# A change to a kernel

A Trainium2 kernel in raw Bass. Each change is traced through the code before it is run; then its result is given, and at the end why.

## The inputs

From the reference program:

~~~python
kernel_name = 'mk_sandwich_d1_jaxref_r8_d1a82f'
~~~

The reference program's inputs, by name, type and shape:

~~~text
L0_attn_x: float32 [8, 512, 128]
L0_attn_Wq: float32 [128, 128]
L0_attn_Wk1: float32 [128, 128]
L0_attn_Wk2: float32 [128, 128]
L0_attn_Wv: float32 [128, 128]
L0_attn_Wo: float32 [128, 128]
L0_attn_lambda_logit: float32 [16]
L0_ffn_gate_w: float32 [8, 128]
L0_ffn_w1: float32 [8, 128, 352]
L0_ffn_w2: float32 [8, 352, 128]
L0_ffn_w3: float32 [8, 128, 352]
L0_ffn_sw1: float32 [128, 192]
L0_ffn_sw2: float32 [192, 128]
L0_ffn_sw3: float32 [128, 192]
~~~

## The kernel

This version passes the check below. Parts that the changes do not touch are left out, as marked.

~~~python
import concourse.bass as bass
from concourse import mybir
from contextlib import ExitStack
def diff_attention_moe_layer(nc, x, Wq, Wk1, Wk2, Wv, Wo, lam, gate_w, w1, w2, w3, sw1, sw2, sw3, out):
    fp32, bf16 = mybir.dt.float32, mybir.dt.bfloat16
    ALU, ACT, AX = mybir.AluOpType, mybir.ActivationFunctionType, mybir.AxisListType
    B, T, D = x.shape
    P = 128
    H = lam.shape[0]
    HD = D // H
    NJ = T // P
    G = 4
    NG = H // G
    STEPS = NJ * NG
    SLOTS = STEPS * G
    E, _, HID = w1.shape
    SH = sw1.shape[1]
    SCALE = float(HD) ** -0.5
    EPS = 1e-5
    PARTS = 3
    KR = PARTS * PARTS * HD
    RING = 3
    groups = [[(0, P), (P, SH - P)]] + [[(0, P), (P, P), (2 * P, HID - 2 * P)] for _ in range(E)]
    items = [(e, c, rows) for e, ch in enumerate(groups) for c, (_, rows) in enumerate(ch)]
# ... lines 25 to 31 stand in the diff
    for s in range(FIRST_SLOT, LAST_SLOT + 1):
        k = len(item_at)
        if k < NI and acc * (NI - 1) >= k * span:
            item_at[s] = k
        acc += weight(s)
# ... lines 37 to 44 stand in the diff
    ctx = ExitStack()
    with ctx:
        def sb(name, shape, dt=fp32):
            return ctx.enter_context(nc.sbuf_tensor(name, shape, dt))
        def bank(name):
            return ctx.enter_context(nc.psum_tensor(name, [P, 512], fp32))
        def sem(name):
# ... lines 52 to 57 stand in the diff
        w2s = sb("w2s", [P, NI, P])
        gact = sb("gact", [P, 2, 3, T])
        th, prod = sb("th", [P, 2, T]), sb("prod", [P, 2, T])
        n2T_new, n2T = sb("n2T_new", [P, T]), sb("n2T", [P, T])
        x1_new, x1 = sb("x1_new", [P, NJ, D]), sb("x1", [P, NJ, D])
        yacc, yexp = sb("yacc", [P, NJ, D]), sb("yexp", [P, 2, NJ, D])
        xin, n1T, xres = sb("xin", [P, NJ, D]), sb("n1T", [P, T]), sb("xres", [P, NJ, D])
# ... lines 65 to 71 stand in the diff
        identb, maskb = sb("identb", [P, P], bf16), sb("maskb", [P, P], bf16)
        maskf = sb("maskf", [P, P])
        nlam = sb("nlam", [P, H])
# ... lines 75 to 81 stand in the diff
        mv = {k: sb(f"mv_{k}", [P, NJ, 2]) for k in kinds}
        ve = {k: sb(f"ve_{k}", [P, NJ]) for k in kinds}
        rstd = {k: sb(f"rstd_{k}", [P, NJ]) for k in kinds}
        lg, sc, se = sb("lg", [P, NJ, E]), sb("sc", [P, NJ, E]), sb("se", [P, NJ])
        m8, lmx = sb("m8", [P, NJ, 8]), sb("lmx", [P, NJ])
        gtv, eqv, cum, comb = sb("gtv", [P, NJ, E]), sb("eqv", [P, NJ, E]), sb("cum", [P, NJ, E]), sb("comb", [P, NJ, E])
        cgt, keep = sb("cgt", [P, NJ]), sb("keep", [P, NJ, E])
        fence_cell, xres_cell = sb("fence_cell", [P, 1]), sb("xres_cell", [P, 1])
        wload = xT[:, 0:2, :].rearrange("p a b -> p (a b)")
        S = [bank(f"S{i}") for i in range(RING)]
# ... lines 92 to 99 stand in the diff
        qf_mono p_mono y_mono g_mono""".split()
        q = {n: sem(n) for n in names}
        stack_loaded = [sem(f"stack_loaded{g}") for g in range(NG)]
        q.update({f"stack_loaded{g}": s for g, s in enumerate(stack_loaded)})
        class Tally:
            def __init__(self, eng, rings=()):
                self.eng, self.n = eng, {}
                for name, depth in rings:
                    self.n[name] = -depth
            def next(self, name, k=1):
                self.n[name] = self.n.get(name, 0) + k
                return self.n[name]
            def wait(self, name, k=1):
                v = self.next(name, k)
                if v > 0:
                    self.eng.wait_ge(q[name], v)
            def rebase(self):
                for name, v in self.n.items():
                    if v > 0:
                        self.eng.wait_ge(q[name], v)
                        self.eng.sem_inc(q[name], -v)
# ... lines 121 to 129 stand in the diff
            with eng.Fori(1, B - 1) as b:
                f(b, True, True, True)
            f(B - 1, True, True, False)
# ... lines 133 to 138 stand in the diff
        @block.sync
        def _(sp):
            t = Tally(sp)
            def store_parts_and_stack(wait_free):
                for m in range(3):
                    t.wait("parts_ready")
                    for i in range(PARTS):
                        sp.dma_start(scratch[m, i].rearrange("d h t -> h d t"),
                                     parts[:, m, i, :]).then_inc(q["parts_stored"], 16)
                t.wait("parts_stored", 16 * 3 * PARTS)
                sp.sem_inc(q["parts_free"], 1)
                for g in range(NG):
                    if wait_free:
                        t.wait("stack_free")
# ... lines 153 to 167 left out
            load_rows(xin, 0).then_inc(q["ld_x"], 16)
            for i, w in enumerate((Wq, Wk1, Wk2, Wv, Wo)):
                sp.dma_start(wload[:, i * P:(i + 1) * P], w).then_inc(q["ld_w"], 16)
            sp.dma_start(wload[0:E, 5 * P:6 * P], gate_w).then_inc(q["ld_w"], 16)
            load_rows(xres, 0).then_inc(q["ld_xres"], 16)
            store_parts_and_stack(False)
            def body(b, attn, prev, nxt):
                if nxt:
                    t.wait("xin_free")
                    load_rows(xin, b + 1).then_inc(q["ld_x"], 16)
                if prev and attn:
                    t.wait("xres_free")
                    load_rows(xres, b).then_inc(q["ld_xres"], 16)
                if nxt:
                    t.wait("stack_in_use")
# ... lines 183 to 192 left out
        def _(pool):
            t = Tally(pool)
            gp = nc.gpsimd
            pool.sem_inc(q["out_stored"], 16)
            def chain(ins):
                ins.then_inc(q["pool_chain"], 1)
                t.wait("pool_chain")
            def wait_mono(name, value):
                pool.wait_ge(q[name], value)
                pool.sem_inc(q["pool_chain"], 1)
                t.wait("pool_chain")
            def inv_sqrt(kind, cols, done):
# ... lines 205 to 207 left out
                gp.tensor_tensor(rstd[kind][:, cols], ve[kind][:, cols], half[:, 0:n], ALU.pow).then_inc(done, 1)
# ... lines 209 to 215 left out
            gp.memset(w1s[:], 0.0)
            chain(gp.memset(w3s[:], 0.0))
            for src, sh, dst in ((w1, sw1, w1s), (w3, sw3, w3s)):
                flat = dst[:, 2:, :].rearrange("p (e c) n -> p e (c n)", e=E)
                pool.dma_start(flat[:, :, 0:HID], src.rearrange("e d h -> d e h")).then_inc(q["ld_ffn"], 16)
                pool.dma_start(dst[:, 0:2, :].rearrange("p c n -> p (c n)")[:, 0:SH], sh).then_inc(q["ld_ffn"], 16)
            w2e = w2s[:, 2:, :].rearrange("p (e c) n -> p e c n", e=E)
            for e, ch in enumerate(groups):
                src = sw2 if e == 0 else w2[e - 1]
                for c, (h0, rows) in enumerate(ch):
# ... lines 226 to 251 stand in the diff
                        e, c, rows = items[k]
                        pool.wait_ge(q["p_mono"], pb + (k + 1))
                        chain(gp.tensor_tensor(th[:, k % 2, :], th[:, k % 2, :], prod[:, k % 2, :], ALU.mult))
                        gp.tensor_tensor(gact[:, e % 2, c, :], th[:, k % 2, :], prod[:, k % 2, :],
                                         ALU.add).then_inc(q["g_mono"], 1)
                    if prev and s in comb_at:
                        e = comb_at[s]
                        wait_mono("y_mono", y + (y_index(attn, prev, e) + 1))
                        if e == 0:
                            t.wait("out_stored", 16)
                            gp.tensor_scalar(yacc[:, :, :], yexp[:, 0, :, :], 1.0, 0.0, ALU.mult,
                                             ALU.add).then_inc(q["acc_done"], 1)
# ... lines 264 to 307 stand in the diff
            t.rebase()
            def exps(n, i, last):
                par, N = n % 2, P * (n // NG + 1)
                f = first_fill[n] + i * len(fills(n))
                for mats in fills(n):
                    t.wait("nm_ready")
                    for c, m in enumerate(mats):
                        ins = nc.scalar.activation(ex[:, par, m, i, 0:N], S[f % RING][:, c * N:(c + 1) * N],
                                                   ACT.Exp, bias=nm[:, par, i, m:m + 1], scale=1.0,
                                                   accum_out=Z[:, par, m, i:i + 1])
                    ins.then_inc(q["last_exps"] if last and f >= FILLS - RING else q["s_free"], 1)
                    f += 1
            def evac_x(n, i):
                N = P * (n // NG + 1)
                evac(xT[:, i, 0:N], TB[:, 0:N]).then_inc(q["t_evac"], 1)
            def body(b, attn, prev, nxt):
# ... lines 324 to 363 stand in the diff
                                             lg[:, :, :].rearrange("p a b -> p (a b)"),
                                             ACT.Exp).then_inc(q["gexp_ready"], 1)
                t.rebase()
            bodies(act, body)
        @block.vector
        def _(dve):
            t = Tally(dve)
            v = nc.vector
            def chain(ins):
                ins.then_inc(q["dve_chain"], 1)
                t.wait("dve_chain")
            def note(ins):
                ins.then_inc(q["dve_chain"], 1)
                return t.next("dve_chain")
            def after(mark):
                dve.wait_ge(q["dve_chain"], mark)
# ... lines 380 to 392 left out
            def fence():
                chain(v.memset(fence_cell[:, :], 0.0))
# ... lines 395 to 405 left out
            chain(v.tensor_scalar(nlam[:, :], nlam[:, :], 1.0, None, ALU.add))
            chain(v.reciprocal(nlam[:, :], nlam[:, :]))
            chain(v.tensor_scalar(nlam[:, :], nlam[:, :], -1.0, None, ALU.mult))
            t.rebase()
            def row_max(n, i):
                par, N = n % 2, P * (n // NG + 1)
                f = first_fill[n] + i * len(fills(n))
                for mats in fills(n):
                    t.wait("s_full")
                    v.tensor_reduce(nm[:, par, i, mats[0]:mats[-1] + 1],
# ... lines 416 to 467 stand in the diff
            def router_exp():
                fence()
# ... lines 470 to 477 stand in the diff
                chain(v.reciprocal(se[:, :], se[:, :]))
                chain(v.tensor_tensor(sc[:, :, :], sc[:, :, :], se[:, :].unsqueeze(2).broadcast_to([P, NJ, E]), ALU.mult))
                for j in range(NJ):
                    m = note(v.max(m8[:, j, :], sc[:, j, :]))
                after(m)
                second = m8[:, :, 1:2].broadcast_to([P, NJ, E])
                v.tensor_tensor(gtv[:, :, :], sc[:, :, :], second, ALU.is_gt)
                v.tensor_tensor(cgt[:, :], m8[:, :, 0], m8[:, :, 1], ALU.is_gt)
                m = note(v.tensor_tensor(eqv[:, :, :], sc[:, :, :], second, ALU.is_equal))
# ... lines 487 to 491 left out
                chain(v.tensor_tensor_scan(cum[:, :, :].rearrange(flat), keep[:, :, :].rearrange(flat),
                                           comb[:, :, :].rearrange(flat), 0.0, ALU.mult, ALU.add))
                chain(v.scalar_tensor_tensor(out=eqv[:, :, :].rearrange(flat), in0=cum[:, :, :].rearrange(flat),
                                             scalar=2.0, in1=eqv[:, :, :].rearrange(flat),
                                             op0=ALU.is_le, op1=ALU.mult))
                chain(v.tensor_tensor(gtv[:, :, :], gtv[:, :, :], eqv[:, :, :], ALU.add))
                chain(v.tensor_tensor(comb[:, :, :], gtv[:, :, :], sc[:, :, :], ALU.mult))
            def body(b, attn, prev, nxt):
# ... lines 500 to 511 stand in the diff
                        if e >= 2:
                            dve.wait_ge(q["acc_done"], e - 1)
                        dst = yexp[:, e % 2, :, :]
                        src = YB[:, :].rearrange("p (j d) -> p j d", j=NJ)
                        if e == 0:
                            v.tensor_copy(dst, src).then_inc(q["y_mono"], 1)
# ... lines 518 to 550 stand in the diff
                        t.next("acc_done", NE)
                        stats("out", [yacc[:, j, :] for j in range(NJ)], range(NJ))
                    if prev and s == FINAL_APPLY:
                        t.wait("rs_out")
                        for j in range(NJ):
                            m = note(normalise(yacc[:, j, :], yacc[:, j, :], "out", j))
                        after(m)
                        v.tensor_tensor(yacc[:, :, :], yacc[:, :, :], x1[:, :, :],
                                        ALU.add).then_inc(q["out_ready"], 1)
# ... lines 560 to 562 left out
        def _(pe):
            t = Tally(pe, [("t_evac", 1), ("s_free", RING)])
            mm, tr = nc.tensor.matmul, nc.tensor.transpose
            def t_fill_wait():
                t.wait("t_evac")
            def t_fill_keep():
                pe.wait_ge(q["t_evac"], t.n["t_evac"] + 1)
            pe.wait_ge(q["ld_w"], 6 * 16)
            pe.wait_ge(q["pe_setup"], 1)
            t_fill_wait()
            for i in range(4):
                last = tr(TB[:, i * P:(i + 1) * P], wload[:, i * P:(i + 1) * P], ident[:, :])
            last.then_inc(q["t_full"], 1)
            t_fill_wait()
# ... lines 577 to 601 stand in the diff
                N = P * (j + 1)
                f = first_fill[n] + i * len(fills(n))
                for mats in fills(n):
                    t.wait("s_free")
                    for c, m in enumerate(mats):
                        first = mm(S[f % RING][:, c * N:(c + 1) * N], stacks[0][:, h, j * P:(j + 1) * P],
                                   stacks[1 + m][:, h, 0:N], start=True, stop=False)
                        if signal:
                            first.then_inc(q[signal], 1)
                            signal = None
                        last = mm(S[f % RING][:, (c + 1) * N - P:(c + 1) * N], identb[:, :], maskb[:, :],
# ... lines 613 to 623 stand in the diff
            def values(n):
                j, g = n // NG, n % NG
                t_fill_keep()
                for c in range(j + 1):
                    for i in range(G):
                        last = mm(OB[32 * i:32 * i + 32, g * P:(g + 1) * P], vpad[:, c, G * g + i, :],
                                  xT[:, i, c * P:(c + 1) * P], start=(c == 0), stop=(c == j))
                if g == NG - 1:
                    last.then_inc(q["o_full"], 1)
            def body(b, attn, prev, nxt):
                pb, yb = p_base(b), y_base(b)
                yn = 0
                def y_wait():
                    nonlocal yn
                    first = isinstance(b, int) and b == 0 and yn == 0
                    if not first:
                        pe.wait_ge(q["y_mono"], yb + yn)
                    yn += 1
# ... lines 642 to 687 stand in the diff
                        pe.wait_ge(q["g_mono"], pb + (last_item[e] + 1))
                        for j in range(NJ):
                            for c, (_, rows) in enumerate(groups[e]):
                                k = last_item[e] - len(groups[e]) + 1 + c
# ... lines 692 to 714 stand in the diff
            bodies(pe, body)
_INS = ['L0_attn_x', 'L0_attn_Wq', 'L0_attn_Wk1', 'L0_attn_Wk2', 'L0_attn_Wv', 'L0_attn_Wo', 'L0_attn_lambda_logit',
        'L0_ffn_gate_w', 'L0_ffn_w1', 'L0_ffn_w2', 'L0_ffn_w3', 'L0_ffn_sw1', 'L0_ffn_sw2', 'L0_ffn_sw3']
# ... lines 718 to 733 left out
~~~

## The check

Each version is built for the chip and then run in the instruction-level simulator with its race detector on. The run must end, and the outputs must be finite and agree with the reference within bounds. A version can fail by a data race, a semaphore race, a deadlock, NaN or inf, wrong values, a read of memory that it has not written, or a refusal by the build. The simulator fills memory that was never written with NaN and refuses most reads of bytes that still belong to an earlier tile.

## Change 1, to the kernel above

~~~diff
--- before.py
+++ after.py
@@ -25,7 +25,7 @@
     NI = len(items)
     last_item = {e: k for k, (e, _, _) in enumerate(items)}
     NE = len(groups)
-    FIRST_SLOT, LAST_SLOT = 18, 56
+    FIRST_SLOT, LAST_SLOT = 16, 55
     weight = lambda s: s // (G * NG) + 1
     span = sum(weight(s) for s in range(FIRST_SLOT, LAST_SLOT))
     item_at, acc = {}, 0
@@ -37,8 +37,12 @@
     assert len(item_at) == NI
     slot_of = {k: s for s, k in item_at.items()}
     gate_at = {slot_of[k] + 1: k for k in range(NI)}
-    down_at = {slot_of[last_item[e]] + 2: e for e in range(NE)}
-    comb_at = {slot_of[last_item[e]] + 3: e for e in range(NE)}
+    DOWN_LAG = 3
+    down_at = {slot_of[last_item[e]] + DOWN_LAG: e for e in range(NE)}
+    comb_at = {slot_of[last_item[e]] + DOWN_LAG + 1: e for e in range(NE)}
+    V_SLOT = 7
+    N1_SLOT, QK_SLOTS, SPLIT_SLOTS = 8, (9, 11, 13), (14, 19, 24)
+    STATS_SLOT, APPLY_SLOT = 2, 5
     FINAL_STATS, FINAL_APPLY = 61, 63
     assert max(comb_at) < FINAL_STATS
     scratch = nc.dram_tensor("qk_parts", (3, PARTS, HD, H, T), bf16).ap()
@@ -52,6 +56,7 @@
             return ctx.enter_context(nc.semaphore(name))
         stacks = [sb(n, [KR, H, T], bf16) for n in ("q_stack", "k1_stack", "k2_stack")]
         ex = sb("ex", [P, 2, 2, G, T])
+        xb = sb("xb", [P, G, T])
         xT = sb("xT", [P, G, T])
         vpad = sb("vpad", [P, NJ, H, 32])
         w1s, w3s = sb("w1s", [P, NI, P]), sb("w3s", [P, NI, P])
@@ -65,7 +70,8 @@
         qf = sb("qf", [P, 3, T])
         parts = sb("parts", [P, 3, PARTS, T], bf16)
         osb = sb("osb", [P, NG, P])
-        on, onT, ao, n2 = sb("on", [P, H, HD]), sb("onT", [P, P]), sb("ao", [P, D]), sb("n2", [P, D])
+        on = sb("on", [P, H, HD])
+        ao, n2, onT = (osb[:, i, :] for i in range(3))
         wT = sb("wT", [P, 5, P])
         gT = sb("gT", [P, E])
         ident = sb("ident", [P, P])
@@ -75,7 +81,7 @@
         nm = sb("nm", [P, 2, G, 2])
         Z = sb("Z", [P, 2, 2, G])
         rz, cz, nc_ = sb("rz", [P, G]), sb("cz", [P, G]), sb("negc", [P, G])
-        zg, den, rden, sab = sb("zg", [P, G]), sb("den", [P, H]), sb("rden", [P, H]), sb("sab", [P, G])
+        zg, den, rden, sab = sb("zg", [P, 2, G]), sb("den", [P, H]), sb("rden", [P, H]), sb("sab", [P, G])
         half = sb("half", [P, 4])
         kinds = ("in", "att", "x1", "out")
         bst = {k: sb(f"bst_{k}", [P, NJ, 6]) for k in kinds}
@@ -92,8 +98,8 @@
         TB, OB, H1B, H3B, YB = bank("TB"), bank("OB"), bank("H1B"), bank("H3B"), bank("YB")
         names = """
         ld_w ld_ffn ld_x ld_xres ld_lam pool_consts lam_exp
-        s_full s_free nm_ready last_exps x_ready e_free t_full t_evac t1_full
-        o_full o_evac on_ready y_full h1_full h3_full h1c_ready acc_done n2t_ready n2_ready
+        s_full s_free nm_ready last_exps x_ready t_full t_evac
+        proj_full proj_evac o_full o_evac  y_full h1_full h3_full h1c_ready acc_done n2t_ready n2_ready
         st_in st_att st_x1 st_out rs_in rs_att rs_x1 rs_out n1_ready xin_free xres_free
         parts_ready parts_stored parts_free stack_in_use stack_free logits_ready gexp_ready
         out_ready out_stored dve_chain pool_chain pe_setup
@@ -121,9 +127,9 @@
                     self.n[name] = min(v, 0)
         def p_base(b):
             return NI * (b - 1)
-        Y_BODY = NE + 2 * NJ
+        Y_BODY = NE + 5 * NJ
         def y_base(b):
-            return 0 if isinstance(b, int) and b == 0 else b * Y_BODY - (NE + 2)
+            return 0 if isinstance(b, int) and b == 0 else b * Y_BODY - (NE + 5 + 1)
         block = ctx.enter_context(nc.Block())
         def bodies(eng, f):
             f(0, True, False, True)
@@ -133,6 +139,16 @@
             f(B, False, True, False)
         def fills(n):
             return [[0, 1]] if n // NG <= 1 else [[0], [1]]
+        def x_buffer(m, attn):
+            return xb if attn or m < STEPS - 1 else ex[:, m % 2, 0, :, :]
+        def lagged(n, i, attn, prev):
+            m, h = (n - 1, 0) if i == G - 1 else (n - 2, i + 1)
+            return m % STEPS, h, attn if m >= 0 else prev
+        def h_banks(k, attn):
+            return (H1B, H3B) if attn or k % 2 == 0 else (S[0], S[1])
+        def logits_here(n, i, attn, prev):
+            return n % NG == 0 and i == 0 and (prev if n <= NG else attn)
+        TAIL_FILLS = ((2, 0), (2, 1), (2, 2), (3, 3))
         FILLS = sum(G * len(fills(n)) for n in range(STEPS))
         assert FILLS % RING == 0
         first_fill = [sum(G * len(fills(m)) for m in range(n)) for n in range(STEPS)]
@@ -226,26 +242,26 @@
                     dst = w2s[0:rows, c, :] if e == 0 else w2e[0:rows, e - 1, c, :]
                     pool.dma_start(dst, src[h0:h0 + rows, :]).then_inc(q["ld_ffn"], 16)
             inv_sqrt("in", slice(0, NJ), q["rs_in"])
-            def split(b, free):
+            def split(b, m, free):
                 if free:
                     t.wait("parts_free")
-                for m in range(3):
-                    wait_mono("qf_mono", 3 * b + (m + 1))
-                    chain(gp.tensor_scalar(parts[:, m, 0, :], qf[:, m, :], 1.0, 0.0, ALU.mult, ALU.add))
-                    chain(gp.tensor_tensor(qf[:, m, :], qf[:, m, :], parts[:, m, 0, :], ALU.subtract))
-                    chain(gp.tensor_scalar(parts[:, m, 1, :], qf[:, m, :], 1.0, 0.0, ALU.mult, ALU.add))
-                    gp.tensor_tensor(parts[:, m, 2, :], qf[:, m, :], parts[:, m, 1, :],
-                                     ALU.subtract).then_inc(q["parts_ready"], 1)
-            split(0, False)
+                wait_mono("qf_mono", 3 * b + (m + 1))
+                chain(gp.tensor_scalar(parts[:, m, 0, :], qf[:, m, :], 1.0, 0.0, ALU.mult, ALU.add))
+                chain(gp.tensor_tensor(qf[:, m, :], qf[:, m, :], parts[:, m, 0, :], ALU.subtract))
+                chain(gp.tensor_scalar(parts[:, m, 1, :], qf[:, m, :], 1.0, 0.0, ALU.mult, ALU.add))
+                gp.tensor_tensor(parts[:, m, 2, :], qf[:, m, :], parts[:, m, 1, :],
+                                 ALU.subtract).then_inc(q["parts_ready"], 1)
+            for m in range(3):
+                split(0, m, False)
             t.rebase()
             def body(b, attn, prev, nxt):
                 y, pb = y_base(b), p_base(b)
                 for s in range(SLOTS):
                     n, i = s // G, s % G
                     tail = (attn or n < NG) and (prev or n >= NG)
-                    if tail and n % NG == 2 and i == 1:
+                    if tail and n % NG == 2 and i == 3:
                         inv_sqrt("att", slice(0, 1), q["rs_att"])
-                    if tail and n % NG == 3 and i == 0:
+                    if tail and n % NG == 3 and i == 1:
                         inv_sqrt("x1", slice(0, 1), q["rs_x1"])
                     if prev and s in gate_at:
                         k = gate_at[s]
@@ -264,44 +280,50 @@
                         else:
                             gp.tensor_tensor(yacc[:, :, :], yacc[:, :, :], yexp[:, e % 2, :, :],
                                              ALU.add).then_inc(q["acc_done"], 1)
-                    if nxt and n == 6 and i == 1:
+                    if nxt and s == STATS_SLOT:
                         inv_sqrt("in", slice(0, NJ), q["rs_in"])
-                    if nxt and n == 9 and i == 1:
-                        split(b + 1, True)
+                    if nxt and s in SPLIT_SLOTS:
+                        m = SPLIT_SLOTS.index(s)
+                        split(b + 1, m, m == 0)
                     if prev and s == FINAL_STATS:
                         inv_sqrt("out", slice(0, NJ), q["rs_out"])
                 t.rebase()
             def y_index(attn, prev, e):
-                s_e = slot_of[last_item[e]] + 2
+                s_e = slot_of[last_item[e]] + DOWN_LAG
                 count = e
                 for s in range(s_e + 1):
                     n, i = s // G, s % G
                     tail = (attn or n < NG) and (prev or n >= NG)
-                    count += tail and (n % NG, i) in ((2, 1), (3, 3))
+                    count += (tail and (n % NG, i) in TAIL_FILLS) + logits_here(n, i, attn, prev)
                 return count
             bodies(pool, body)
             pool.wait_ge(q["out_stored"], 16)
         @block.scalar
         def _(act):
-            t = Tally(act, [("e_free", 2)])
+            t = Tally(act)
             act.dma_start(nlam[:, :], lam.partition_broadcast(P)).then_inc(q["ld_lam"], 16)
             act.wait_ge(q["ld_lam"], 16)
             nc.scalar.activation(nlam[:, :], nlam[:, :], ACT.Exp, scale=-1.0).then_inc(q["lam_exp"], 1)
             act.wait_ge(q["pool_consts"], 1)
             nc.scalar.copy(identb[:, :], ident[:, :])
             nc.scalar.copy(maskb[:, :], maskf[:, :]).then_inc(q["pe_setup"], 1)
-            def evac(dst, src, scale=None):
+            def evac(dst, src):
                 t.wait("t_full")
-                f = nc.scalar.copy(dst, src) if scale is None else nc.scalar.mul(dst, src, scale)
-                return f
+                return nc.scalar.copy(dst, src)
             evac(wT[:, 0:4, :].rearrange("p a b -> p (a b)"), TB[:, :]).then_inc(q["t_evac"], 1)
             t.wait("t_full")
             nc.scalar.copy(wT[:, 4, :], TB[:, 0:P])
             nc.scalar.copy(gT[:, :], TB[:, P:P + E]).then_inc(q["t_evac"], 1)
+            def evac_proj(dst, src, done, scale=1.0):
+                t.wait("proj_full")
+                if scale == 1.0:
+                    nc.scalar.copy(dst, src).then_inc(q[done], 1)
+                else:
+                    nc.scalar.mul(dst, src, scale).then_inc(q[done], 1)
             def evac_n1():
-                evac(n1T[:, :], TB[:, :]).then_inc(q["t_evac"], 1)
+                evac_proj(n1T[:, :], H3B[:, :], "proj_evac")
             def evac_qk(m):
-                evac(qf[:, m, :], TB[:, :], SCALE if m == 0 else None).then_inc(q["qf_mono"], 1)
+                evac_proj(qf[:, m, :], (H1B, H3B)[m % 2][:, :], "qf_mono", SCALE if m == 0 else 1.0)
             evac_n1()
             for m in range(3):
                 evac_qk(m)
@@ -324,40 +346,30 @@
                 gb = p_base(b)
                 for s in range(SLOTS):
                     n, i = s // G, s % G
-                    if attn and i == 0:
-                        t.wait("e_free")
                     if attn:
                         exps(n, i, not nxt)
-                    haveB = attn if n >= 1 else prev
                     haveC = attn if n >= 2 else prev
-                    tail = (attn or n < NG) and (prev or n >= NG)
-                    if tail and n % NG == 2 and i == 0:
-                        evac(onT[:, :], TB[:, 0:P]).then_inc(q["t_evac"], 1)
-                    if tail and n % NG == 3 and i == 2:
-                        jt = (n // NG - 1) % NJ
-                        evac(n2T_new[:, jt * P:(jt + 1) * P], TB[:, 0:P]).then_inc(q["t_evac"], 1)
-                    if nxt and n == 7 and i == 2:
-                        evac_n1()
-                    if nxt and (n, i) in ((8, 0), (8, 1), (9, 0)):
-                        evac_qk(((8, 0), (8, 1), (9, 0)).index((n, i)))
-                    if haveC and i == 1 and n % NG == 1:
+                    m, h, have = lagged(n, i, attn, prev)
+                    if have:
+                        evac_x(m, h)
+                    if haveC and i == 3 and n % NG == 1:
                         t.wait("o_full")
                         nc.scalar.copy(osb[:, :, :].rearrange("p a b -> p (a b)"), OB[:, :]).then_inc(q["o_evac"], 1)
+                    if attn and s == V_SLOT:
+                        evac_proj(vpad[:, :, :, 0:HD].rearrange("p a b c -> p (a b) c"),
+                                  H1B[:, :].rearrange("p (a c) -> p a c", c=HD), "proj_evac")
+                    if nxt and s == N1_SLOT:
+                        evac_n1()
+                    if nxt and s in QK_SLOTS:
+                        evac_qk(QK_SLOTS.index(s))
                     if prev and s in item_at:
                         k = item_at[s]
                         if k >= 2:
                             act.wait_ge(q["g_mono"], gb + (k - 1))
                         t.wait("h1_full")
-                        nc.scalar.activation(th[:, k % 2, :], H1B[:, :], ACT.Tanh, scale=0.5)
-                        nc.scalar.mul(prod[:, k % 2, :], H1B[:, :], 0.5).then_inc(q["h1c_ready"], 1)
-                    nb = (n - 1) % STEPS
-                    if haveB and i >= 2:
-                        evac_x(nb, 2 * (i - 2))
-                        evac_x(nb, 2 * (i - 2) + 1)
-                    if attn and n == 1 and i == 3:
-                        t.wait("t_full")
-                        nc.scalar.copy(vpad[:, :, :, 0:HD].rearrange("p a b c -> p (a b) c"),
-                                       TB[:, :].rearrange("p (a c) -> p a c", c=HD)).then_inc(q["t_evac"], 1)
+                        h1_bank, _ = h_banks(k, attn)
+                        nc.scalar.activation(th[:, k % 2, :], h1_bank[:, :], ACT.Tanh, scale=0.5)
+                        nc.scalar.mul(prod[:, k % 2, :], h1_bank[:, :], 0.5).then_inc(q["h1c_ready"], 1)
                     if prev and s == NG * G + 1:
                         t.wait("logits_ready")
                         nc.scalar.activation(sc[:, :, :].rearrange("p a b -> p (a b)"),
@@ -416,52 +428,69 @@
                                     S[f % RING][:, 0:len(mats) * N].rearrange("p (m n) -> p m n", n=N),
                                     AX.X, ALU.max, negate=True).then_inc(q["nm_ready"], 1)
                     f += 1
-            def coefs(n):
-                par, g = n % 2, n % NG
-                chain(v.reciprocal(rz[:, :], Z[:, par, 1, :]))
-                chain(v.tensor_tensor(cz[:, :], rz[:, :], Z[:, par, 0, :], ALU.mult))
-                chain(v.tensor_tensor(nc_[:, :], cz[:, :], nlam[:, G * g:G * g + G], ALU.mult))
-            def combine(n, i):
-                par, N = n % 2, P * (n // NG + 1)
-                v.scalar_tensor_tensor(out=ex[:, par, 0, i, 0:N], in0=ex[:, par, 1, i, 0:N],
-                                       scalar=nc_[:, i:i + 1], in1=ex[:, par, 0, i, 0:N],
+            def coefs_and_abs_sums(n, haveB, haveC):
+                m, par = (n - 1) % STEPS, (n - 1) % 2
+                g = m % NG
+                if haveB:
+                    note(v.reciprocal(rz[:, :], Z[:, par, 1, :]))
+                    note(v.tensor_scalar(zg[:, par, :], Z[:, par, 0, :], 1e-6, None, ALU.mult))
+                    note(v.tensor_tensor(cz[:, :], nlam[:, G * g:G * g + G], Z[:, par, 0, :], ALU.mult))
+                if haveC:
+                    if not haveB:
+                        note(v.memset(fence_cell[:, :], 0.0))
+                    N = P * ((n - 2) % STEPS // NG + 1)
+                    after(t.n["dve_chain"])
+                    src = x_buffer((n - 2) % STEPS, haveB)
+                    note(v.tensor_reduce(sab[:, :], src[:, :, 0:N], AX.X, ALU.add, apply_absolute_value=True))
+                if haveB:
+                    if not haveC:
+                        after(t.n["dve_chain"])
+                    mark = note(v.tensor_tensor(nc_[:, :], cz[:, :], rz[:, :], ALU.mult))
+                    after(mark)
+            def denominators(m):
+                g = m % NG
+                note(v.tensor_tensor(den[:, G * g:G * g + G], sab[:, :], zg[:, m % 2, :], ALU.max))
+            def combine(m, h, dst):
+                par, N = m % 2, P * (m // NG + 1)
+                v.scalar_tensor_tensor(out=dst[:, h, 0:N], in0=ex[:, par, 1, h, 0:N],
+                                       scalar=nc_[:, h:h + 1], in1=ex[:, par, 0, h, 0:N],
                                        op0=ALU.mult, op1=ALU.add).then_inc(q["x_ready"], 1)
-            def abs_sums(n):
-                par, g, N = n % 2, n % NG, P * (n // NG + 1)
-                chain(v.tensor_scalar(zg[:, :], Z[:, par, 0, :], 1e-6, None, ALU.mult))
-                v.tensor_reduce(sab[:, :], ex[:, par, 0, :, 0:N], AX.X, ALU.add,
-                                apply_absolute_value=True).then_inc(q["e_free"], 1)
-            def denominators(n):
-                g = n % NG
-                v.tensor_tensor(den[:, G * g:G * g + G], sab[:, :], zg[:, :], ALU.max).then_inc(q["dve_chain"], 1)
-                t.next("dve_chain")
             def tail_slot(n, i):
                 jt = (n // NG - 1) % NJ
-                if n % NG == 1 and i == 3:
+                if n % NG == 2 and i == 0:
                     after(t.n["dve_chain"])
                     chain(v.reciprocal(rden[:, :], den[:, :]))
-                if n % NG == 2 and i == 0:
-                    t.wait("t1_full")
-                    v.tensor_tensor(on[:, :, :], TB[:, :].rearrange("p (h d) -> p h d", d=32)[:, :, 0:HD],
+                    t.wait("y_full")
+                    v.tensor_tensor(on[:, :, :], YB[:, :].rearrange("p (h d) -> p h d", d=32)[:, :, 0:HD],
                                     rden[:, :].unsqueeze(2).broadcast_to([P, H, HD]),
-                                    ALU.mult).then_inc(q["on_ready"], 1)
+                                    ALU.mult).then_inc(q["y_mono"], 1)
                 if n % NG == 2 and i == 1:
+                    t.wait("y_full")
+                    v.tensor_copy(onT[:, :], YB[:, 0:P]).then_inc(q["y_mono"], 1)
+                if n % NG == 2 and i == 2:
                     t.wait("y_full")
                     v.tensor_copy(ao[:, :], YB[:, 0:D]).then_inc(q["y_mono"], 1)
                     fence()
                     stats("att", [ao[:, :]], [0])
-                if n % NG == 2 and i == 3:
+                if n % NG == 3 and i == 0:
                     t.wait("rs_att")
                     chain(normalise(ao[:, :], ao[:, :], "att", 0))
                     if jt == 0:
                         t.wait("ld_xres", 16)
                     chain(v.tensor_tensor(x1_new[:, jt, :], ao[:, :], xres[:, jt, :], ALU.add))
                     stats("x1", [x1_new[:, jt, :]], [0])
-                if n % NG == 3 and i == 1:
+                if n % NG == 3 and i == 2:
                     t.wait("rs_x1")
                     normalise(n2[:, :], x1_new[:, jt, :], "x1", 0).then_inc(q["n2_ready"], 1)
                     if jt == NJ - 1:
                         v.memset(xres_cell[:, :], 0.0).then_inc(q["xres_free"], 1)
+                if n % NG == 3 and i == 3:
+                    t.wait("y_full")
+                    v.tensor_copy(n2T_new[:, jt * P:(jt + 1) * P], YB[:, 0:P]).then_inc(q["y_mono"], 1)
+                    if jt == NJ - 1:
+                        fence()
+                        v.tensor_copy(n2T[:, :], n2T_new[:, :]).then_inc(q["n2t_ready"], 1)
+                        v.tensor_copy(x1[:, :, :], x1_new[:, :, :])
             def read_logits(jt):
                 t.wait("y_full")
                 v.tensor_copy(lg[:, jt, :], YB[:, 0:E]).then_inc(q["y_mono"], 1)
@@ -470,8 +499,6 @@
                 chain(v.tensor_reduce(lmx[:, :], lg[:, :, :], AX.X, ALU.max))
                 v.tensor_tensor(lg[:, :, :], lg[:, :, :], lmx[:, :].unsqueeze(2).broadcast_to([P, NJ, E]),
                                 ALU.subtract).then_inc(q["logits_ready"], 1)
-                v.tensor_copy(x1[:, :, :], x1_new[:, :, :])
-                v.tensor_copy(n2T[:, :], n2T_new[:, :]).then_inc(q["n2t_ready"], 1)
             def router_top2():
                 t.wait("gexp_ready")
                 chain(v.tensor_reduce(se[:, :], sc[:, :, :], AX.X, ALU.add))
@@ -500,12 +527,18 @@
                 for s in range(SLOTS):
                     n, i = s // G, s % G
                     tail = (attn or n < NG) and (prev or n >= NG)
-                    haveB = attn if n >= 1 else prev
-                    nb = (n - 1) % STEPS
+                    haveB, haveC = attn if n >= 1 else prev, attn if n >= 2 else prev
                     if attn:
                         row_max(n, i)
-                    if n % NG == 0 and i == 0 and (prev if n <= NG else attn):
-                        read_logits((n // NG - 2) % NJ)
+                    if i == 2:
+                        if haveB and not attn:
+                            t.wait("last_exps", RING)
+                        coefs_and_abs_sums(n, haveB, haveC)
+                    m, h, have = (n - 1, i - 2, haveB) if i >= 2 else (n - 2, i + 2, haveC)
+                    if have:
+                        combine(m % STEPS, h, x_buffer(m % STEPS, attn))
+                    if haveC and i == 3:
+                        denominators((n - 2) % STEPS)
                     if prev and s in comb_at:
                         e = comb_at[s]
                         t.wait("y_full")
@@ -518,33 +551,23 @@
                         else:
                             v.tensor_tensor(dst, src, comb[:, :, e - 1:e].broadcast_to([P, NJ, D]),
                                             ALU.mult).then_inc(q["y_mono"], 1)
-                    if tail:
-                        tail_slot(n, i)
                     if prev and s in gate_at:
                         k = gate_at[s]
                         t.wait("h1c_ready")
                         t.wait("h3_full")
-                        v.tensor_tensor(prod[:, k % 2, :], prod[:, k % 2, :], H3B[:, :],
+                        v.tensor_tensor(prod[:, k % 2, :], prod[:, k % 2, :], h_banks(k, attn)[1][:, :],
                                         ALU.mult).then_inc(q["p_mono"], 1)
-                    if prev and s == NG * G:
+                    if tail:
+                        tail_slot(n, i)
+                    if logits_here(n, i, attn, prev):
+                        read_logits((n // NG - 2) % NJ)
+                    if prev and s == NG * G + 1:
                         router_exp()
-                    if prev and s == NG * G + 2:
+                    if prev and s == NG * G + 3:
                         router_top2()
-                    if haveB and i == 2:
-                        if not attn:
-                            t.wait("last_exps", RING)
-                        coefs(nb)
-                        combine(nb, 0)
-                        combine(nb, 1)
-                    if haveB and i == 3:
-                        combine(nb, 2)
-                        combine(nb, 3)
-                        abs_sums(nb)
-                        fence()
-                        denominators(nb)
-                    if nxt and n == 6 and i == 0:
+                    if nxt and s == STATS_SLOT:
                         ln_in_stats()
-                    if nxt and n == 7 and i == 1:
+                    if nxt and s == APPLY_SLOT:
                         ln_in_apply()
                     if prev and s == FINAL_STATS:
                         dve.wait_ge(q["acc_done"], NE)
@@ -577,25 +600,23 @@
             tr(TB[:, 0:P], wload[:, 4 * P:5 * P], ident[:, :])
             tr(TB[:, P:P + E], wload[0:E, 5 * P:6 * P], ident[0:E, 0:E]).then_inc(q["t_full"], 1)
             def n1_transposes():
-                t_fill_wait()
                 t.wait("n1_ready")
                 for j in range(NJ):
-                    last = tr(TB[:, j * P:(j + 1) * P], xin[:, j, :], ident[:, :])
-                last.then_inc(q["t_full"], 1)
-            def project(m, b, after_projection):
-                if after_projection:
-                    pe.wait_ge(q["qf_mono"], 3 * b + m)
-                else:
-                    t_fill_keep()
-                half_t = T // 2
-                first = mm(TB[:, 0:half_t], wT[:, m, :], n1T[:, 0:half_t], start=True, stop=True)
+                    last = tr(H3B[:, j * P:(j + 1) * P], xin[:, j, :], ident[:, :])
+                last.then_inc(q["proj_full"], 1)
+            def project(m, b):
+                bank, half_t = (H1B, H3B)[m % 2], T // 2
+                if m == 2:
+                    pe.wait_ge(q["qf_mono"], 3 * b + 1)
+                first = mm(bank[:, 0:half_t], wT[:, m, :], n1T[:, 0:half_t], start=True, stop=True)
                 if m == 0:
                     first.then_inc(q["xin_free"], 1)
-                mm(TB[:, half_t:T], wT[:, m, :], n1T[:, half_t:T], start=True, stop=True).then_inc(q["t_full"], 1)
+                mm(bank[:, half_t:T], wT[:, m, :], n1T[:, half_t:T], start=True, stop=True).then_inc(q["proj_full"], 1)
             n1_transposes()
+            t.wait("proj_evac")
+            t_fill_keep()
             for m in range(3):
-                project(m, 0, m > 0)
-            pe.wait_ge(q["qf_mono"], 3)
+                project(m, 0)
             t.rebase()
             def scores(n, i, signal=None):
                 j, h = n // NG, G * (n % NG) + i
@@ -613,11 +634,11 @@
                                   start=False, stop=True)
                     last.then_inc(q["s_full"], 1)
                     f += 1
-            def transposes(n, i, signal=None):
+            def transposes(m, h, src, signal=None):
                 t.wait("x_ready")
                 t_fill_wait()
-                for c in range(n // NG + 1):
-                    last = tr(TB[:, c * P:(c + 1) * P], ex[:, n % 2, 0, i, c * P:(c + 1) * P], ident[:, :])
+                for c in range(m // NG + 1):
+                    last = tr(TB[:, c * P:(c + 1) * P], src[:, h, c * P:(c + 1) * P], ident[:, :])
                     if signal and c == 0:
                         last.then_inc(q[signal], 1)
                 last.then_inc(q["t_full"], 1)
@@ -642,46 +663,49 @@
                 for s in range(SLOTS):
                     n, i = s // G, s % G
                     tail = (attn or n < NG) and (prev or n >= NG)
-                    haveB = attn if n >= 1 else prev
                     haveC = attn if n >= 2 else prev
-                    nb, ncs = (n - 1) % STEPS, (n - 2) % STEPS
                     jt = (n // NG - 1) % NJ
                     if attn:
                         if n < NG and i == 0:
                             t.wait(f"stack_loaded{n}", 16 * PARTS * (PARTS + 2))
-                        scores(n, i, "stack_in_use" if nxt and n == NG and i == 0 else None)
+                        scores(n, i, "stack_in_use" if nxt and n == NG - 1 and i == 0 else None)
                     if tail and n % NG == 2 and i == 0:
-                        t.wait("on_ready")
-                        t_fill_wait()
-                        tr(TB[:, 0:P], on[:, :, :].rearrange("p h d -> p (h d)"), ident[:, :]).then_inc(q["t_full"], 1)
+                        y_wait()
+                        t.wait("o_evac")
+                        for g in range(NG):
+                            last = tr(YB[:, g * P:(g + 1) * P], osb[:, g, :], ident[:, :])
+                        last.then_inc(q["y_full"], 1)
                     if tail and n % NG == 2 and i == 1:
                         y_wait()
-                        t_fill_keep()
+                        tr(YB[:, 0:P], on[:, :, :].rearrange("p h d -> p (h d)"), ident[:, :]).then_inc(q["y_full"], 1)
+                    if tail and n % NG == 2 and i == 2:
+                        y_wait()
                         mm(YB[:, 0:D], onT[:, :], wT[:, 4, :], start=True, stop=True).then_inc(q["y_full"], 1)
-                    if tail and n % NG == 3 and i == 2:
-                        t.wait("n2_ready")
-                        t_fill_wait()
-                        tr(TB[:, 0:P], n2[:, :], ident[:, :]).then_inc(q["t_full"], 1)
                     if tail and n % NG == 3 and i == 3:
                         y_wait()
-                        t_fill_keep()
-                        mm(YB[:, 0:E], n2T_new[:, jt * P:(jt + 1) * P], gT[:, :], start=True,
+                        t.wait("n2_ready")
+                        tr(YB[:, 0:P], n2[:, :], ident[:, :]).then_inc(q["y_full"], 1)
+                    if logits_here(n, i, attn, prev):
+                        y_wait()
+                        jl = (n // NG - 2) % NJ
+                        mm(YB[:, 0:E], n2T_new[:, jl * P:(jl + 1) * P], gT[:, :], start=True,
                            stop=True).then_inc(q["y_full"], 1)
-                    if nxt and n == 7 and i == 2:
+                    if haveC and i == 3:
+                        values((n - 2) % STEPS)
+                    m, h, have = lagged(n, i, attn, prev)
+                    if have:
+                        transposes(m, h, x_buffer(m, attn), "stack_free" if nxt and n >= STEPS - NG and i == 3 else None)
+                    if attn and s == V_SLOT:
+                        for j in range(NJ):
+                            last = mm(H1B[:, j * P:(j + 1) * P], n1T[:, j * P:(j + 1) * P], wT[:, 3, :],
+                                      start=True, stop=True)
+                        last.then_inc(q["proj_full"], 1)
+                    if nxt and s == N1_SLOT:
                         n1_transposes()
-                    if nxt and (n, i) in ((8, 0), (8, 1), (9, 0)):
-                        m = ((8, 0), (8, 1), (9, 0)).index((n, i))
-                        project(m, b + 1, m == 1)
-                    if haveC and i == 1:
-                        values(ncs)
-                    if prev and s in item_at:
-                        k = item_at[s]
-                        if k == 0:
-                            t.wait("n2t_ready")
-                        else:
-                            pe.wait_ge(q["p_mono"], pb + k)
-                        mm(H1B[:, :], w1s[:, k, :], n2T[:, :], start=True, stop=True).then_inc(q["h1_full"], 1)
-                        mm(H3B[:, :], w3s[:, k, :], n2T[:, :], start=True, stop=True).then_inc(q["h3_full"], 1)
+                    if attn and s == QK_SLOTS[0]:
+                        t.wait("proj_evac", 2 if nxt else 1)
+                    if nxt and s in QK_SLOTS:
+                        project(QK_SLOTS.index(s), b + 1)
                     if prev and s in down_at:
                         e = down_at[s]
                         y_wait()
@@ -692,23 +716,19 @@
                                 last = mm(YB[:, j * P:(j + 1) * P], gact[0:rows, e % 2, c, j * P:(j + 1) * P],
                                           w2s[0:rows, k, :], start=(c == 0), stop=(c == len(groups[e]) - 1))
                         last.then_inc(q["y_full"], 1)
-                    if haveB and i >= 2:
-                        if nxt and i == 2 and n in (8, 9):
-                            pe.wait_ge(q["qf_mono"], 3 * (b + 1) + (2 if n == 8 else 3))
-                        transposes(nb, 2 * (i - 2), "stack_free" if nxt and n >= STEPS - NG and i == 3 else None)
-                        transposes(nb, 2 * (i - 2) + 1)
-                    if attn and n == 1 and i == 3:
-                        t_fill_wait()
-                        for j in range(NJ):
-                            last = mm(TB[:, j * P:(j + 1) * P], n1T[:, j * P:(j + 1) * P], wT[:, 3, :],
-                                      start=True, stop=True)
-                        last.then_inc(q["t_full"], 1)
-                    if haveC and n % NG == 1 and i == 3:
-                        t_fill_keep()
-                        t.wait("o_evac")
-                        for g in range(NG):
-                            last = tr(TB[:, g * P:(g + 1) * P], osb[:, g, :], ident[:, :])
-                        last.then_inc(q["t1_full"], 1)
+                    if prev and s in item_at:
+                        k = item_at[s]
+                        if k == 0:
+                            t.wait("n2t_ready")
+                            if nxt:
+                                pe.wait_ge(q["qf_mono"], 3 * (b + 1) + 3)
+                        elif attn:
+                            pe.wait_ge(q["p_mono"], pb + k)
+                        elif k >= 2:
+                            pe.wait_ge(q["p_mono"], pb + (k - 1))
+                        h1_bank, h3_bank = h_banks(k, attn)
+                        mm(h1_bank[:, :], w1s[:, k, :], n2T[:, :], start=True, stop=True).then_inc(q["h1_full"], 1)
+                        mm(h3_bank[:, :], w3s[:, k, :], n2T[:, :], start=True, stop=True).then_inc(q["h3_full"], 1)
                 if attn and not prev:
                     pe.wait_ge(q["ld_ffn"], 16 * (4 + NI))
                 t.rebase()
~~~

### Trace

1. Inventory, in diff order.
- Slots: `FIRST_SLOT, LAST_SLOT = 16, 55`, `DOWN_LAG = 3`, and named slots for V, n1, QK, split and stats.
- Buffers: new `xb`; `ao`, `n2`, `onT` become slices of `osb`; `zg` gets two parities.
- Semaphores: `e_free`, `t1_full`, `on_ready` go; `proj_full`, `proj_evac` come. `Y_BODY` and `y_base` change.
- Helpers: `x_buffer`, `lagged`, `h_banks`, `logits_here`, `TAIL_FILLS`.
- Pool: split runs one matrix per slot.
- Scalar: projections are evacuated from H1B/H3B, x from TB one head per slot.
- Vector: coefficients, absolute sums, combine and denominators are regrouped; the tail moves to YB.
- PE: transposes lag, projections move to H1B/H3B, the last body's odd items use S[0]/S[1].

2. Sizes. `wT` slices and T-wide banks give D = 128, T = 512, NJ = 4. KR = 9·HD ≤ 128 with `G = 4` points to HD = 8, H = 16, NG = 4, STEPS = 16, SLOTS = 64. E = 8 would give NI = 2+24 = 26.

3. Does `xb` still fit? Bytes per partition:
- stacks 49152, ex 32768, xb/xT/vpad 24576: 106496
- w1s, w3s, w2s 39936: 146432
- gact 12288, th and prod 8192, n2T pair 4096, x1 pair 4096: 175104
- yacc and yexp 6144, xin/n1T/xres 6144, qf 6144, parts 9216: 202752
- osb 2048, on 512, wT 2560, identity and mask tiles 1.5 KiB, small tiles about 2.1 KiB: roughly 211600

The Trainium skill's SBUF page gives about 208 KiB usable, so it fits with about 1.2 KiB to spare under these sizes. Eight PSUM banks: S×3 plus five.

4. Are the `osb` slices overwritten too early? `onT` is written after the second `t.wait("y_full")` of the tail, and the four reads of `osb` precede the first `y_full` on PE. PE reads `n2` at n%4==3, i==3. The next `osb` write, at n%4==1, i==3, follows `t.wait("o_full")`, set by a later matmul in `values`. The skill's TensorE page has matmuls completing in program order. Closed.

5. Does dropping `e_free` let `exps(n,i)` overwrite `ex` before combine has read it? `exps(n,i)` waits `nm_ready` from `row_max(n,i)`. combine(n-2,0) and (n-2,1) sit at step n-1, i=2,3, and (n-2,2), (n-2,3) at step n, i=0,1. Each precedes that row_max on Vector. It holds.

6. Is Z complete when coefficients(m) run at (m+1, 2)? For one fill per slot, the fill of (m+1,2) is three after that of (m,3). Its `t.wait("s_free")` with RING = 3 therefore needs exactly the exps of (m,3). Across bodies, 96 fills rebase from -3 to 93 and leave three counts, so the third fill needs fill 95. In the last body `t.wait("last_exps", RING)` replaces this. It holds.

7. `xb` reuse: combine(m+1,0) at (m+2,2) follows row_max of that slot, whose `s_full` follows PE's transposes through (m+2,1), that is h=0..2. The later heads have the same margin. In the last body m=15 goes to `ex[:, 1, 0]`, and all three users agree at n=0,1: `x_buffer(15, False)` in combine (n=0 i=2,3; n=1 i=0,1), in `lagged`, and in the sum at n=1 with haveB False. At n=0 the sum uses `x_buffer(14, True)`, which is xb. Consistent.

8. H1B/H3B: n1 fills H3B at slot 8 and V fills H1B at 7. Slot 9 waits `proj_evac` 2. m=2 waits `qf_mono` 3b+1. Item 0 waits `qf_mono` 3(b+1)+3. In the last body S[0]/S[1] are first written after item 0's `n2t_ready`, which Vector raises after `last_exps`. Closed.

9. YB order: per slot PE does tail, logits, then down; comb runs a slot later on Vector, before the tail. Body 0 has 12 tail fills and 2 logits, 14; `y_base(1)` = NE+20-(NE+6) = 14. No cycle appears.

10. Vector's same-engine dependencies. The removed `abs_sums` was followed by `fence()` before `denominators`. What now stands between writing `sab` and reading it?
- Writer, i==2: `note(v.tensor_reduce(sab[:, :], src[:, :, 0:N], ...))`. `note` only increments.
- Reader, i==3: `note(v.tensor_tensor(den..., sab[:, :], zg[:, m % 2, :], ALU.max))`.
- Middle body, n=5: haveB is true, so `mark = note(... nc_ ...)` and `after(mark)` follow the reduce. The wait covers `sab`, as Vector is FIFO.
- First body, n=1: haveC is false; neither exists.
- Last body, n=0: haveB = prev = True, so `after(mark)` is there.
- Last body, n=1: `haveB, haveC = attn if n >= 1 else prev, attn if n >= 2 else prev` gives False, True. The memset is noted, `after` waits for it, the reduce is noted, and `if haveB:` is skipped. No wait on the reduce follows.

11. Does anything else in slots 6 and 7 of the last body supply that wait? `row_max` needs attn. At i=2 combine has haveB False; at i=3 it comes before denominators and is also off. Items start at 16, so comb and gate are absent. `tail_slot` has branches only for n%4 of 2 or 3. `logits_here` needs n%4==0, routers are at 17 and 19, and STATS and APPLY need nxt. The reduce and the max are therefore consecutive Vector instructions with no wait.

12. Is queue order enough? The skill's Vector page says the drain does not make a same-engine read-after-write safe: without a semaphore, a consecutive instruction that uses a reduce's [P, 1] result as its per-partition scalar reads it stale. `sab` is [P, 4], a short result too. The first later wait, `after(t.n["dve_chain"])` at n=2, comes after the read.

13. Remaining: in the same body `den` is read at n%4==2 behind `after(t.n["dve_chain"])`. `rden` is chained and `ao` is fenced before its stats. No other gap turned up.

14. Ranking. The `sab` hazard is on every schedule, since f(B, False, True, False) always runs. No earlier build refusal, deadlock or semaphore fault was found. Forecast: the race detector reports an unordered write and read of `sab` in the last body at n=1.

Verdict before the run: it fails with a data race (chance of passing: 9 in 100).

### Result

The version failed with a data race.

~~~text
RaceCondition: Single-core race (core 0)
READ(sab) without proper synchronization with prior op WRITE(sab) which is DVE instruction #3081, but this READ is only synchronized with DVE instructions through #3080.
Prior Instruction I-4638 : DVE TensorReduce wait:S[dve_chain]>=7 out=[dt.float32@sab_set:[[4, 128], [1, 4]]] in=[dt.float32@ex_set+4096:[[8192, 128], [512, 4], [1, 512]]] op=AluOpType.add axis=AxisListType.X apply_absolute_value=True  update:S[dve_chain]++1
Current Instruction I-4639 : DVE TensorTensor out=[dt.float32@den_set+12:[[16, 128], [1, 4]]] in=[dt.float32@sab_set:[[4, 128], [1, 4]], dt.float32@zg_set+4:[[8, 128], [1, 4]]] op=AluOpType.max  update:S[dve_chain]++1
~~~

## Trying a fix

Steps 10 to 12 found this: I-4638 is the last body's n=1 reduce writing `sab`, Vector instruction #3081, and I-4639 is `denominators` reading it, synchronized only through #3080. The repair must wait on the reduce's mark when `haveB` is false; other paths already do.

~~~diff
--- before.py
+++ after.py
@@ -442,5 +442,7 @@
                     after(t.n["dve_chain"])
                     src = x_buffer((n - 2) % STEPS, haveB)
-                    note(v.tensor_reduce(sab[:, :], src[:, :, 0:N], AX.X, ALU.add, apply_absolute_value=True))
+                    mark = note(v.tensor_reduce(sab[:, :], src[:, :, 0:N], AX.X, ALU.add, apply_absolute_value=True))
+                    if not haveB:
+                        after(mark)
                 if haveB:
                     if not haveC:
~~~

The added wait names the count the reduce itself raises, so `denominators` starts after `sab` is written. `after` changes neither the tally nor the semaphore, so later counts and the rebase stay right, and it cannot deadlock because the reduce stands ahead of it. No space is added. The remaining risk is a second fault later in the last body, where odd items use `S[0]` and `S[1]`; their waits and the YB counts recount correctly. Chance of passing: 88 in 100.

The patched version failed with a data race.

~~~text
RaceCondition: Single-core race (core 0)
READ(yacc) without proper synchronization with prior op WRITE(yacc) which is Pool instruction #783, but this READ is only synchronized with Pool instructions through #782.
Prior Instruction I-1164 :  PL TensorTensor wait:S[pool_chain]>=36 out=[dt.float32@yacc_set:[[512, 128], [1, 512]]] in=[dt.float32@yacc_set:[[512, 128], [1, 512]], dt.float32@yexp_set+512:[[1024, 128], [1, 512]]] op=AluOpType.add  update:S[acc_done]++1
Current Instruction I-1168 :  PL TensorTensor wait:S[pool_chain]>=37 out=[dt.float32@yacc_set:[[512, 128], [1, 512]]] in=[dt.float32@yacc_set:[[512, 128], [1, 512]], dt.float32@yexp_set:[[1024, 128], [1, 512]]] op=AluOpType.add  update:S[acc_done]++1
~~~

### A second try, on top of the first

The `sab` race is gone; a fault it hid now shows. Pool adds expert 8 into `yacc` while expert 7's add, #783, is covered only through #782. That add raises `acc_done`, which Pool never waits on, and `wait_mono` proves only its own `sem_inc`. With step 2's sizes, items 22 and 25 take slots 52 and 55. `DOWN_LAG` = 3 puts expert 7's combine at 56, after the last gate, 56, and expert 8's at 59. A middle body still runs `inv_sqrt("att", ...)` at slot 59 (n=14, i=3), likely with a chained wait; the last body has `tail` false there. A repair must wait for the previous add. Pool waiting for `acc_done` at e does so under every schedule, whatever the slots; all earlier pairs have gates between them.

~~~diff
--- before.py
+++ after.py
@@ -279,4 +279,5 @@
                                              ALU.add).then_inc(q["acc_done"], 1)
                         else:
+                            pool.wait_ge(q["acc_done"], e)
                             gp.tensor_tensor(yacc[:, :, :], yacc[:, :, :], yexp[:, e % 2, :, :],
                                              ALU.add).then_inc(q["acc_done"], 1)
~~~

At expert e exactly e adds have raised `acc_done`, so the wait is met and covers the preceding write. Vector lowers the count only after waiting for `NE`, hence after Pool's last wait, and the next body's `y_mono` wait orders that lowering before Pool waits again. No count changes. The new risk is a semaphore race on `acc_done`, or a further fault in the last slots; neither shows in the printed lines. Chance of passing: 88 in 100.

The patched version passed the check.

The passing run confirms both waits together and cures both races; neither version ran on a chip. `pool.wait_ge(q["acc_done"], e)` supplies the missing order between experts 7 and 8, and it also stands at the earlier pairs, which a gate's `chain` already orders. "`wait_mono` proves only its own `sem_inc`" is false: it also waits for `y_mono`, which for expert 8 covers `acc_done` up to 7, not expert 7's add. The `inv_sqrt` chain was guessed from left-out lines.

## Why change 1 failed

The deciding rule for `sab` is the Trainium skill's Vector page: queue order and the drain do not make a same-engine read after write safe. On trn2 it reports stale reads of a `tensor_reduce` statistic used as the next instruction's per-partition scalar, and of the tail of a just-written tile read by a `tensor_copy`. Here `sab` is a short tensor input, so the same exposure on a chip is inferred; a stale read would likely use m = 14's sums for heads 12 to 15. Before the change, `fence()` stood between `abs_sums(nb)` and `denominators(nb)`.

For `yacc` the rule that the check applies is that an addition that reads a buffer must be ordered after the completion of the previous write, even on the same queue; a wait on a later Pool compute instruction gives that order too. Before the change, expert 7's addition stood in slot 56 and item 25's gate in slot 57, so that gate's `chain` came before expert 8's addition in slot 59. With the new slots the gate precedes expert 7's addition. The skill's GPSIMD page describes stale reads of partitions that a different core wrote; both additions cover the same 128 partitions, so this pair is not that case.

The trace in hindsight. The trace's forecast was right about the first fault. Steps 10 and 11 decided it, by enumerating the haveB/haveC combinations; step 12 supplied the chip rule. Recounted: 96 fills, 12 + 2 = 14 Y fills, and the 106496, 146432, 175104 and 202752 byte sums all hold.

Step 13's "No other gap turned up" is where the trace fell short: it looked only at Vector. The second run showed the gap on Pool between expert 7's and expert 8's additions, and the patched version closes it. Both tries' forecasts rated the remaining risk as small; the first looked for a second fault at `S[0]`, `S[1]` and the YB counts, not at the Pool queue.

The first message's strides and offsets confirm T = 512, H = 16 and m = 15; that the run reached the race settles that this build was accepted. E = 8 in step 2, on which the space total and the slot numbers rest, stands in the input list (`L0_ffn_w1: float32 [8, 128, 352]`). The second message's `yexp` offsets, 512 and then 0, fit an odd expert followed by an even one, as 7 and 8 are.

To carry over. When a fence between a same-engine write and read is replaced by a wait inside a conditional, enumerate every combination of the conditions, pipeline-draining last trips included, and find the wait between that writer and reader in each. When slots move, do the same for every pair whose wait came from an unrelated instruction between them.
